# A change to a kernel

A Trainium2 kernel in raw Bass. Each change is traced through the code before it is run; then its result is given, and at the end why.

## The inputs

From the reference program:

~~~python
kernel_name = 'mk_recurrent_d2_jaxref_r8_3e0e69'
~~~

The reference program's inputs, by name, type and shape:

~~~text
L0_attn_x: float32 [8, 512, 128]
L0_attn_Wq: float32 [128, 128]
L0_attn_bq: float32 [128]
L0_attn_Wk: float32 [128, 128]
L0_attn_bk: float32 [128]
L0_attn_Wv: float32 [128, 128]
L0_attn_bv: float32 [128]
L0_attn_Wo: float32 [128, 128]
L0_attn_bo: float32 [128]
L0_ffn_ln_w: float32 [128]
L0_ffn_ln_b: float32 [128]
L0_ffn_router_w: float32 [128, 8]
L0_ffn_gate_w: float32 [8, 128, 256]
L0_ffn_up_w: float32 [8, 128, 256]
L0_ffn_down_w: float32 [8, 256, 128]
L0_ffn_sh_gate: float32 [128, 256]
L0_ffn_sh_up: float32 [128, 256]
L0_ffn_sh_down: float32 [256, 128]
L1_attn_W_in: float32 [128, 256]
L1_attn_conv_w: float32 [256, 1, 4]
L1_attn_conv_b: float32 [256]
L1_attn_W_x: float32 [256, 40]
L1_attn_W_dt: float32 [8, 256]
L1_attn_b_dt: float32 [256]
L1_attn_A_log: float32 [256, 16]
L1_attn_D: float32 [256]
L1_attn_W_out: float32 [256, 128]
L1_ffn_w_gate: int32 [384, 128]
L1_ffn_w_up: int32 [384, 128]
L1_ffn_w_down: int32 [128, 384]
~~~

## The kernel

This version passes the check below. Parts that the changes do not touch are left out, as marked.

~~~python
import concourse.bass as bass
from concourse import mybir
from contextlib import ExitStack
def attention_moe_mamba_ffn(nc, t, out):
    fp32 = mybir.dt.float32
    i32 = mybir.dt.int32
    u32 = mybir.dt.uint32
    ALU = mybir.AluOpType
    ACT = mybir.ActivationFunctionType
    X = mybir.AxisListType.X
    ds = bass.ds
    P = 128
    NB, L, D = t["x"].shape
    TPB = L // P
    NT = NB * TPB
# ... lines 16 to 21 left out
    KH = DI // P
# ... lines 23 to 31 left out
    with ctx:
        def sb(name, shape, dt=fp32):
            return ctx.enter_context(nc.sbuf_tensor(name, shape, dt))
        def sem(name):
            return ctx.enter_context(nc.semaphore(name))
# ... lines 37 to 50 left out
        psum = ctx.enter_context(nc.psum_tensor("psum", [P, 8, 512], fp32))
# ... lines 52 to 90 left out
        s_passed = sem("waits_passed")
        def alone(eng):
            eng.sem_inc(s_passed, 1)
        s_w = sem("weights_loaded")
        s_we = sem("attention_and_expert_weights_loaded")
        s_lw = sem("layer1_weights_loaded")
        s_x = [sem(f"x_loaded_{i}") for i in range(NB)]
        s_amin = sem("p4_A_bounded")
        s_aexp = sem("p4_A_exp")
# ... lines 100 to 113 left out
        with ExitStack() as ph:
# ... lines 115 to 130 left out
            first = sb1("first", [P, NT])
# ... lines 132 to 142 left out
            S = {n: sem("p1_" + n) for n in
                 ("xn", "z", "xT_ps", "zT_ps", "xnT", "nfT", "vo_ps", "vo", "logit_ps", "top", "half", "score",
                  "nf_ps", "xs")}
            s_dve = sem("p1_dve_step")
            s_var = sem("p1_variance_ready")
            s_std = sem("p1_std_ready")
            s_eps = sem("p1_eps_set")
            s_rs = sem("p1_rstd_ready")
            s_zero = sem("p1_zeros_ready")
            s_zd = sem("p1_slots_zeroed")
            s_ids = sem("p1_row_numbers_ready")
            s_ones = sem("p1_bv_ones")
            s_bvb = sem("p1_bv_broadcast")
            s_wvo = sem("p1_wvo_ps")
            s_wvo_sb = sem("p1_wvo_sb")
            s_vob = sem("p1_vo_bias_ready")
            s_oh = sem("p2_onehot_ready")
            s_cnt = sem("p2_counts_ps")
# ... lines 161 to 168 left out
            def _(sp):
                for b in range(NB):
                    sp.dma_start(x_all[:, b * TPB:(b + 1) * TPB, :],
                                 t["x"][b].rearrange("(j p) d -> p j d", p=P)).then_inc(s_x[b], 16)
                sp.wait_ge(s_w, 16 * 12)
                for dst, src in [(WqT[:, :], t["WqT"]), (WkT[:, :], t["WkT"]),
# ... lines 175 to 180 left out
                    sp.dma_start(dst, src).then_inc(s_we, 16)
                sp.wait_ge(s_ids, 1)
                z4 = xs_dram.rearrange("(a p r) d -> a p (r d)", a=4, p=P)
                for a in range(4):
                    sp.dma_start(z4[a], zeros[:, :, :].rearrange("p r e -> p (r e)")).then_inc(s_zd, 16)
                sp.wait_ge(s_zd, 64)
# ... lines 187 to 253 left out
            def _(act):
# ... lines 255 to 265 left out
                def turned_z(b):
                    act.wait_ge(S["zT_ps"], b + 1)
                    nc.scalar.activation(nfT_all[:, b * L:(b + 1) * L], bank[bZ[b % 2]], ACT.Identity,
                                         bias=cols[:, 3:4], scale=cols[:, 2:3]).then_inc(S["nfT"], 1)
# ... lines 270 to 282 left out
                nc.scalar.activation(std[:, 0, :], sumsq[:, :], ACT.Sqrt, bias=eps[:, 0:1], scale=1.0 / D)\
# ... lines 284 to 287 left out
                nc.scalar.activation(std[:, 1, :], tmp[:, :], ACT.Sqrt, bias=eps[:, 0:1], scale=1.0 / D)\
# ... lines 289 to 300 left out
            def _(dve):
# ... lines 302 to 384 left out
                link(nc.vector.tensor_reduce(first[:, :], eq[:, :, :], X, ALU.min))
                link(nc.vector.tensor_tensor(onehot[:, :, :], first[:, None, :].to_broadcast([P, NE, NT]),
# ... lines 387 to 416 left out
        with ExitStack() as ph:
# ... lines 418 to 437 left out
            S = {n: sem("p3_" + n) for n in names}
            s_sc = sem("p3_scattered")
            s_cr = sem("p3_credits_given")
            def at(b, n, c):
                return (b + 1) * names[n] + c
# ... lines 443 to 452 left out
            E = {n: sem("p4_" + n) for n in ("xT_ps", "xT", "gu_ps", "th", "ha", "hm", "hT_ps", "hT", "y_ps", "y")}
            s_in = [sem(f"p4_slots_loaded_{i}") for i in range(XN)]
            s_out = [sem(f"p4_rows_sent_{i}") for i in range(UN)]
# ... lines 456 to 461 left out
            def _(sp):
                kh = "(h p) a -> p h a"
                with nc.allow_non_contiguous_dma("columns of small vectors"):
                    for dst, src in [(W_in[:, :], t["W_in"]),
# ... lines 466 to 472 left out
                        sp.dma_start(dst, src).then_inc(s_lw, 16)
                sp.wait_ge(S["k_ps"], at(NB - 1, "k_ps", 1))
                sp.wait_ge(s_sc, NT * 16)
                for u in range(XN):
                    sp.dma_start(xs_t[:, u, :], slots(xs_dram, u)).then_inc(s_in[u], 16)
                sp.wait_ge(S["shg_ps"], at(NB - 1, "shg_ps", KI))
                sp.dma_start(taps_b, t["conv_w"].rearrange("c k -> (c k)").rearrange("(a n) -> a n", a=1)
                             .to_broadcast([P, TAPS * DI])).then_inc(s_lw, 16)
                for dst, src in [(wi[:, 0:HID], t["wg"]), (wi[:, HID:2 * HID], t["wu"]),
                                 (wi[:, 2 * HID:3 * HID].rearrange("p (k d) -> p k d", d=D),
                                  t["wd"].rearrange("(k p) d -> p k d", p=P))]:
                    sp.dma_start(dst, src).then_inc(s_lw, 16)
                for u in range(SLOT_TILES - XN):
                    sp.wait_ge(E["xT_ps"], u + 1)
                    sp.wait_ge(s_out[u % UN], 16 * (u // UN + 1))
                    sp.dma_start(xs_t[:, u % XN, :], slots(xs_dram, u + XN)).then_inc(s_in[u % XN], 16)
# ... lines 489 to 505 left out
            def _(pe):
# ... lines 507 to 529 left out
                    def w(n, c):
                        pe.wait_ge(S[n], at(b, n, c))
# ... lines 532 to 593 left out
                def up(u):
# ... lines 595 to 599 left out
                    alone(pe)
                    nc.tensor.matmul(bank[2 + u % 2], xT[:, u % 2, :], gud_flat[:, ds(expert[u], 2 * I)],
                                     start=True, stop=True).then_inc(E["gu_ps"], 1)
                def turn_h(u):
# ... lines 604 to 606 left out
                    elif u == 1:
# ... lines 608 to 614 left out
                def dn(u):
# ... lines 616 to 618 left out
                    elif u == 1:
                        pe.wait_ge(S["res"], at(NB - 1, "res", 1))
                    alone(pe)
# ... lines 622 to 644 left out
            def _(act):
                def keys(b):
                    act.wait_ge(S["k_ps"], at(b, "k_ps", 1))
                    act.wait_ge(S["s_ps"], at(b, "s_ps", 0))
                    nc.scalar.activation(k_w[:, :], bank[6], ACT.Identity, bias=cols[:, 1:2]).then_inc(S["k_sb"], 1)
# ... lines 650 to 659 left out
                def round_(b, more):
                    def w(n, c):
                        act.wait_ge(S[n], at(b, n, c))
                    def probs(j):
# ... lines 664 to 667 left out
                        nc.scalar.activation(PR[:, j % 2, :], W[:, j % 2, :], ACT.Exp, bias=nbias[:, j:j + 1],
# ... lines 669 to 729 left out
            def _(dve):
# ... lines 731 to 744 left out
                def round_(b, first, more):
                    def w(n, c):
                        dve.wait_ge(S[n], at(b, n, c))
# ... lines 748 to 779 left out
                    if not first:
                        inverse(b - 1)
                    shared(0)
                    if not first:
# ... lines 784 to 816 left out
                def layer1_weights(k):
# ... lines 818 to 821 left out
                    elif k < 5:
# ... lines 823 to 826 left out
                    elif k < 7:
                        h = k - 5
                        nc.vector.tensor_scalar(W_outD[:, h, :], W_out[:, h, :], Dcol[:, h:h + 1], None, ALU.mult)
                    elif k < 10:
                        m = slice((k - 7) * 2 * P, (k - 6) * 2 * P)
                        nc.vector.tensor_scalar(wgu[:, m], wi[:, m], DEQUANT, None, ALU.mult)
                    elif k == 10:
                        nc.vector.tensor_scalar(wd[:, :, :].rearrange("p k d -> p (k d)"), wi[:, 2 * HID:3 * HID],
                                                0.5 * DEQUANT, None, ALU.mult)
                    elif k == 11:
# ... lines 837 to 844 left out
        with ExitStack() as ph:
# ... lines 846 to 849 left out
            RA = 2
            ON_ACT = (5, 7, 9, 15)
            ON_DVE = tuple(n for n in range(NS) if n not in ON_ACT)
            Bbc = attn_all[:, :, :].rearrange("p j d -> p (j d)").rearrange("p (n l) -> p n l", l=L)
            Bbc2 = nf_all[:, :, :].rearrange("p j d -> p (j d)").rearrange("p (n l) -> p n l", l=L)
            def B_pair(q):
                half = Bbc2 if q < NP // 2 else Bbc
                m = (2 * q) % (NS // 2)
                return half[:, m:m + 2, :]
            hring = xnT_all[:, :].rearrange("p (r n l) -> p r n l", n=2, l=L)
            dbx = nfT_all[:, :].rearrange("p (r n l) -> p r n l", n=2, l=L)
            dA = psum[:, 0:2 * RA, :].rearrange("p (r n) l -> p r n l", n=2)
            tc_ = sb6("tconv", [P, KH, L])
            xv = sb6("xv", [P, KH, L])
            tf = sb6("tf", [P, L])
            fa = sb6("fa", [P, L])
            hff = sb6("hff", [P, KF, L])
            ssmT = sb6("ssmT", [P, L])
            Cc = sb6("Cc", [P, 2, TPB, NS])
            tg = sb6("tg", [P, L])
            G1 = sb6("G1", [P, 2, L])
            ab = sb6("ab", [P, KH, L])
            rl = sb6("rl", [P, KH, L])
            lg = sb6("lg", [P, KH, L])
            e1 = sb6("e1", [P, KH, L])
            delta = sb6("delta", [P, 2, KH, L])
            du = sb6("du", [P, 2, KH, L])
            acc = sb6("acc", [P, 2, TPB, D])
            skip_sb = sb6("skip_sb", [P, 2, TPB, D])
            ts = sb6("ts", [P, len(ON_ACT), TPB, D])
            accP = sb6("accP", [P, TPB, D])
            ow = sb6("ow", [P, TPB, D])
            GROUPS = ((0,), (1, 2), (3, 4, 5, 6, 7))
            mean1 = sb6("mean1", [P, NT])
            var1 = sb6("var1", [P, NT])
            tmp1 = sb6("tmp1", [P, NT])
            std1 = sb6("std1", [P, NT])
            rs1 = sb6("rs1", [P, NT])
            eps1 = sb6("eps1", [P, 1])
            over = xnT_all[:, :]
            g_w = over[:, 4 * L:6 * L].rearrange("p (r l) -> p r l", l=L)
            sg = over[:, 6 * L:8 * L].rearrange("p (r l) -> p r l", l=L)
            xn1 = ts
            F = {n: sem("p5_" + n) for n in ("col", "si", "sg", "x1", "bn", "mv", "var", "std", "rs", "xn", "xT_ps", "xT")}
            s_moe = [sem(f"p5_gathered_{i}") for i in range(2)]
            s_set = sem("p6_zeros_set")
# ... lines 896 to 901 stand in the diff
                     "ts": len(ON_ACT), "accP": len(ON_ACT),
                     "dA": 2 * NP, "dbx": 2 * NP, "scan": 2 * NP, "G": NS, "acc": len(ON_DVE) * TPB, "os": 1, "og": 1, "ow": 1}
            S = {n: sem("p6_" + n) for n in names}
            def at(b, n, c):
                return (b + 2) * names[n] + c
            bM, Gb = (4, 5), (6, 7)
            def drained(eng, b, n):
                if n < 0:
                    b, n = b - 1, n + NS
                if n in ON_ACT:
                    eng.wait_ge(S["ts"], at(b, "ts", ON_ACT.index(n) + 1))
                else:
                    eng.wait_ge(S["acc"], at(b, "acc", (ON_DVE.index(n) + 1) * TPB))
            def rounds(eng, round_):
                round_(-1, 1, scan=False, prep=True, ahead=True, end=False)
                round_(0, 0, scan=True, prep=True, ahead=True, end=False)
                with eng.Fori(0, (NB - 4) // 2) as r:
                    round_(r * 2 + 1, 1, scan=True, prep=True, ahead=True, end=True)
                    round_(r * 2 + 2, 0, scan=True, prep=True, ahead=True, end=True)
                round_(NB - 3, 1, scan=True, prep=True, ahead=True, end=True)
                round_(NB - 2, 0, scan=True, prep=True, ahead=False, end=True)
                round_(NB - 1, 1, scan=True, prep=False, ahead=False, end=True)
                round_(NB, 0, scan=False, prep=False, ahead=False, end=True)
            block = ph.enter_context(nc.Block())
            @block.sync
            def _(sp):
                def round_(b, p, scan, prep, ahead, end):
                    if prep:
                        sp.wait_ge(S["ssm"], at(b + 1, "ssm", 1))
                        alone(sp)
                        sp.dma_start(bt_dram[ds(b + 1, 1)].rearrange("a n l -> (a n) l"), ssmT[RDT:RDT + NS, :])\
                            .then_inc(s_bst, 16)
                    if end:
                        sp.wait_ge(S["ow"], at(b - 1, "ow", 1))
                        alone(sp)
                        sp.dma_start(out[ds(b - 1, 1)].rearrange("a (j p) d -> p (a j) d", p=P), ow[:, :, :])\
                            .then_inc(s_o, 16)
                    if prep:
                        sp.wait_ge(s_bst, (b + 3) * 16)
                        alone(sp)
                        for q in range(NP):
                            if not scan and q == NP // 2:
                                sp.wait_ge(F["sg"], NB)
                            sp.wait_ge(S["dbx"], at(b, "dbx", 2 * q + 2))
                            alone(sp)
                            sp.dma_start(B_pair(q), bt_dram[ds(b + 1, 1), 2 * q:2 * q + 2, :].to_broadcast([P, 2, L]))\
                                .then_inc(s_bld[q], 16)
                rounds(sp, round_)
                sp.wait_ge(s_o, 16 * (NB + 1))
            @block.gpsimd
            def _(pool):
                for n, per in names.items():
                    pool.sem_inc(S[n], 2 * per)
                pool.sem_inc(s_bst, 16)
                pool.sem_inc(s_o, 16)
                for b in range(NB):
                    if b >= 2:
                        pool.wait_ge(s_moe[b % 2], 16 * (b // 2))
                    pool.dma_start(res_all[:, b * TPB:(b + 1) * TPB, :],
                                   moe_dram[b * L:(b + 1) * L, :].rearrange("(j p) d -> p j d", p=P),
                                   accum_op=ALU.add).then_inc(s_moe[b % 2], 16)
                def round_(b, p, scan, prep, ahead, end):
                    def w(n, c):
                        pool.wait_ge(S[n], at(b + 1, n, c))
                    def sum_scaled(c, i):
                        pool.wait_ge(S["ts"], at(c, "ts", i + 1))
                        pool.wait_ge(S["accP"], at(c, "accP", i if i > 1 else 0))
                        if i == 1:
                            pool.wait_ge(S["og"], at(c - 1, "og", 1))
                        nc.gpsimd.tensor_tensor(accP[:, :, :], ts[:, 0, :, :] if i == 1 else accP[:, :, :],
                                                ts[:, i, :, :], ALU.add).then_inc(S["accP"], 2 if i == 1 else 1)
                    def output():
                        pool.wait_ge(S["acc"], at(b - 1, "acc", len(ON_DVE) * TPB))
                        pool.wait_ge(S["accP"], at(b - 1, "accP", len(ON_ACT)))
                        pool.wait_ge(s_o, b * 16)
                        nc.gpsimd.tensor_tensor(ow[:, :, :], acc[:, 1 - p, :, :], accP[:, :, :], ALU.add)\
                            .then_inc(S["os"], 1)
                        pool.wait_ge(S["os"], at(b - 1, "os", 1))
                        pool.wait_ge(S["G1"], at(b - 1, "G1", 1))
                        nc.gpsimd.tensor_tensor(ow[:, :, :], ow[:, :, :],
                                                G1[:, 1 - p, :].rearrange("p (j d) -> p j d", d=D),
                                                ALU.mult).then_inc(S["og"], 1)
                        pool.wait_ge(S["og"], at(b - 1, "og", 1))
                        nc.gpsimd.tensor_tensor(ow[:, :, :], ow[:, :, :], x_all[:, ds((b - 1) * TPB, TPB), :], ALU.add)\
                            .then_inc(S["ow"], 1)
# ... lines 987 to 1008 stand in the diff
                            .then_inc(S["du"], 1)
                    if scan:
                        pool.wait_ge(S["du"], at(b, "du", 1))
                        for q in range(NP):
                            if q == 1 and end:
                                sum_scaled(b - 1, 2)
# ... lines 1015 to 1027 stand in the diff
                                i = 2 * q + h
                                pool.wait_ge(S["scan"], at(b, "scan", i + 1 - R))
                                nc.gpsimd.tensor_tensor(dbx[:, i % R, :, :], B_pair(q),
                                                        du[:, p, h:h + 1, :].to_broadcast([P, 2, L]), ALU.mult)\
                                    .then_inc(S["dbx"], 1)
                        if prep:
                            drives()
                    elif end:
                        sum_scaled(b - 1, 2)
                        sum_scaled(b - 1, 3)
                        output()
                rounds(pool, round_)
            @block.tensor
            def _(pe):
                def mm(o, l, r, start=True, stop=True):
                    return nc.tensor.matmul(o, l, r, start=start, stop=stop)
                def x_in(c, h):
                    if h == 0:
                        pe.wait_ge(S["hf"], at(c - 1, "hf", 0))
                    else:
                        pe.wait_ge(S["G1"], at(c - 1, "G1", 0))
                    for d in range(TAPS):
                        ins = mm(bank[bM[h]][:, d:L], W_taps[:, TAPS - 1 - d, h * P:(h + 1) * P],
                                 xn1T_all[:, ds(c * L, L - d)], d == 0, d == TAPS - 1)
                    ins.then_inc(S["xv_ps"], 1)
                def round_(b, p, scan, prep, ahead, end):
                    bS, bC, bD = (bM[1], bM[1], bM) if scan else (0, 1, (2, 3))
                    def w(n, c):
                        pe.wait_ge(S[n], at(b + 1, n, c))
                    def project(n):
                        if not scan:
                            return
                        q = n // 2
                        pe.wait_ge(S["scan"], at(b, "scan", 2 * q + 2))
                        drained(pe, b, n - 2)
                        for j in range(TPB):
                            for h in range(KH):
                                ins = mm(bank[Gb[n % 2]][:, j * P:(j + 1) * P],
                                         hring[:, (2 * q + h) % R, n % 2, j * P:(j + 1) * P], W_out[:, h, :],
                                         h == 0, h == KH - 1)
                        ins.then_inc(S["G"], 1)
                    def ffn_up(k):
                        if prep:
                            w("rl", KH)
                        else:
                            pe.wait_ge(S["G1"], at(b, "G1", 0))
                        pe.wait_ge(S["hf"], at(b, "hf", k))
                        mm(bank[bM[0]], wgu[:, k * P:(k + 1) * P], xn1T_all[:, ds(b * L, L)])
                        mm(bank[bM[1]], wgu[:, HID + k * P:HID + (k + 1) * P], xn1T_all[:, ds(b * L, L)])\
                            .then_inc(S["ff_ps"], 1)
                    def ssm():
                        w("xv", KH)
                        for h in range(KH):
                            ins = mm(bank[bM[0]][0:RX, :], W_x[:, h, :], xv[:, h, :], h == 0, h == KH - 1)
                        ins.then_inc(S["ssm_ps"], 1)
                    def C_rows():
                        w("ssm", 1)
                        if scan:
                            w("acc0", 1)
                        for j in range(TPB):
                            ins = nc.tensor.transpose(bank[bC][:, j * P:(j + 1) * P],
                                                      ssmT[:, j * P:(j + 1) * P], ident)
                        ins.then_inc(S["C_ps"], 1)
                    def dt(h):
                        w("ssm", 1)
                        if h and scan:
                            w("C", 1)
                        mm(bank[bD[h]], W_dt[:, h * P:(h + 1) * P], ssmT[:, :]).then_inc(S["dt_ps"], 1)
                    def skip():
                        for j in range(TPB):
                            for h in range(KH):
                                ins = mm(bank[bS][:, j * P:(j + 1) * P], xv[:, h, j * P:(j + 1) * P],
                                         W_outD[:, h, :], h == 0, h == KH - 1)
                        ins.then_inc(S["acc_ps"], 1)
                    def ffn_down():
                        pe.wait_ge(S["hf"], at(b, "hf", KF))
                        for j in range(TPB):
                            for k in range(KF):
                                ins = mm(bank[bM[1]][:, j * P:(j + 1) * P], hff[:, k, j * P:(j + 1) * P], wd[:, k, :],
                                         k == 0, k == KF - 1)
                        ins.then_inc(S["dn_ps"], 1)
                    def first_preparation():
                        ssm()
                        dt(0)
                        dt(1)
                        turn(1)
                        turn(2)
                        skip()
# ... lines 1116 to 1124 stand in the diff
                    if scan and prep and not end:
                        pe.wait_ge(F["xT"], NB)
                    if prep and not scan:
                        first_preparation()
                        return
                    for q in range(NP):
                        if q:
                            project(2 * q - 2)
                            project(2 * q - 1)
                        if prep:
                            if q == 0:
                                ssm()
                                skip()
                            elif q == 1:
                                C_rows()
                                dt(0)
                                dt(1)
                        if scan:
                            if 2 <= q < 5:
                                ffn_up(q - 2)
                            elif q == 5:
                                ffn_down()
                        if q >= 6 and ahead:
                            x_in(b + 2, q - 6)
                    project(NS - 2)
                    project(NS - 1)
                def turn(i):
                    pe.wait_ge(F["xn"], i + 1)
                    if i >= 2:
                        pe.wait_ge(F["xT"], i - 1)
                    for j in range(TPB):
                        ins = nc.tensor.transpose(bank[Gb[i % 2]][:, j * P:(j + 1) * P], xn1[:, i % 4, j, :], ident)
                    ins.then_inc(F["xT_ps"], 1)
                pe.wait_ge(s_set, 1)
                turn(0)
                pe.wait_ge(F["xT"], 1)
                x_in(0, 0)
                x_in(0, 1)
                rounds(pe, round_)
# ... lines 1164 to 1172 stand in the diff
                        for k in range(2):
                            ins = nc.scalar.activation(dA[:, i % RA, k, 1:L], delta[:, p, h, 1:L], ACT.Exp,
                                                       scale=A[:, h, 2 * q + k:2 * q + k + 1])
                        ins.then_inc(S["dA"], 1)
                def gates(i):
                    act.wait_ge(s_moe[i % 2], 16 * (i // 2 + 1))
                    if i >= 2:
                        act.wait_ge(F["sg"], i - 1)
                    nc.scalar.activation(g_w[:, i % 2, :], res_all[:, i * TPB:(i + 1) * TPB, :]
                                         .rearrange("p j d -> p (j d)"), ACT.Silu).then_inc(F["si"], 1)
                def roots(g):
                    act.wait_ge(F["var"], g + 1)
                    c = slice(GROUPS[g][0] * TPB, (GROUPS[g][-1] + 1) * TPB)
                    nc.scalar.activation(std1[:, c], var1[:, c], ACT.Sqrt, bias=eps1[:, 0:1], scale=1.0 / D).then_inc(F["std"], 1)
                def turned(i):
                    act.wait_ge(F["xT_ps"], i + 1)
                    nc.scalar.activation(xn1T_all[:, i * L:(i + 1) * L], bank[Gb[i % 2]], ACT.Copy).then_inc(F["xT"], 1)
                def conv_silu(c, h):
                    act.wait_ge(S["xv_ps"], at(c, "xv_ps", h + 1))
                    act.wait_ge(S["xv"], at(c, "xv", h + 1 - KH))
                    nc.scalar.activation(tc_[:, h, :], bank[bM[h]], ACT.Tanh, bias=convb[:, h:h + 1])\
                        .then_inc(S["tc"], 1)
                    act.wait_ge(S["tc"], at(c, "tc", h + 1))
                    nc.scalar.activation(bank[bM[h]], bank[bM[h]], ACT.Identity, bias=convb[:, h:h + 1])\
                        .then_inc(S["yh"], 1)
                def scale_state(c, p, i):
                    n = ON_ACT[i]
                    act.wait_ge(S["G"], at(c, "G", n + 1))
                    act.wait_ge(S["C"], at(c, "C", 1))
                    act.wait_ge(S["accP"], at(c, "accP", max(i, 1) + 1 - len(ON_ACT)))
                    for j in range(TPB):
                        ins = nc.scalar.activation(ts[:, i, j, :], bank[Gb[n % 2]][:, j * P:(j + 1) * P], ACT.Copy,
                                                   scale=Cc[:, p, j, n:n + 1])
                    ins.then_inc(S["ts"], 1)
                def round_(b, p, scan, prep, ahead, end):
                    bS, bC, bD = (bM[1], bM[1], bM) if scan else (0, 1, (2, 3))
                    def w(n, c):
                        act.wait_ge(S[n], at(b + 1, n, c))
                    def ffn_tanh(k):
                        act.wait_ge(S["ff_ps"], at(b, "ff_ps", k + 1))
                        act.wait_ge(S["fa"], at(b, "fa", k))
                        nc.scalar.activation(tf[:, :], bank[bM[0]], ACT.Tanh, scale=0.5).then_inc(S["tf"], 1)
                    def ssm_out():
                        w("ssm_ps", 1)
                        w("dt_ps", 0)
                        act.wait_ge(s_bst, (b + 2) * 16)
                        nc.scalar.activation(ssmT[0:RX, :], bank[bM[0]][0:RX, :], ACT.Copy).then_inc(S["ssm"], 1)
                    def C_out():
                        w("C_ps", 1)
                        drained(act, b - 1, NS - 1)
                        drained(act, b - 1, NS - 2)
                        nc.scalar.activation(Cc[:, 1 - p, :, :],
# ... lines 1225 to 1235 stand in the diff
                    def exp_neg():
                        w("rl", KH)
# ... lines 1238 to 1248 stand in the diff
                        nc.scalar.activation(e1[:, :, :], e1[:, :, :], ACT.Identity, bias=1.0, scale=-1.0)\
                            .then_inc(S["e1"], 1)
                    def skip_out():
                        w("acc_ps", 1)
                        act.wait_ge(S["acc"], at(b - 1, "acc", TPB))
                        nc.scalar.activation(skip_sb[:, 1 - p, :, :], bank[bS].rearrange("p (j d) -> p j d", d=D),
                                             ACT.Copy)\
                            .then_inc(S["acc0"], 1)
                    def gate_tanh():
                        act.wait_ge(S["dn_ps"], at(b, "dn_ps", 1))
                        act.wait_ge(S["G1"], at(b, "G1", 0))
                        nc.scalar.activation(tg[:, :], bank[bM[1]], ACT.Tanh).then_inc(S["tg"], 1)
                    def first_preparation():
                        ssm_out()
                        abs_relu(0)
                        abs_relu(1)
                        exp_neg()
# ... lines 1266 to 1281 stand in the diff
                    if prep and not scan:
                        first_preparation()
                        return
                    for q in range(NP):
                        if scan and q + 1 < NP:
                            decays(b, p, q + 1)
                        if q == 0 and end:
                            scale_state(b - 1, 1 - p, 3)
                        if scan and 3 <= q < 6:
                            scale_state(b, p, q - 3)
                        if scan and 2 <= q < 5:
                            ffn_tanh(q - 2)
                        if scan and q == 5:
                            gate_tanh()
                        if not prep:
                            continue
                        if q == 0:
                            ssm_out()
                            skip_out()
                        elif q == 1:
                            C_out()
                            abs_relu(0)
                            abs_relu(1)
                            exp_neg()
                        elif q == 2:
                            ln_one_plus()
                        elif q == 3:
                            one_plus()
                            one_minus()
                        elif q == 6 and ahead:
                            conv_silu(b + 2, 0)
                        elif q == 7:
                            decays(b + 1, 1 - p, 0)
                            if ahead:
                                conv_silu(b + 2, 1)
                gates(0)
                roots(0)
                gates(1)
                turned(0)
                gates(2)
                gates(3)
                gates(4)
                conv_silu(0, 0)
                gates(5)
                conv_silu(0, 1)
# ... lines 1327 to 1331 left out
            def _(dve):
# ... lines 1333 to 1378 left out
                def round_(b, p, scan, prep, ahead, end):
                    def w(n, c):
                        dve.wait_ge(S[n], at(b + 1, n, c))
                    def ws(n, c):
                        dve.wait_ge(S[n], at(b, n, c))
                    def scans(q):
                        if not scan:
                            return
                        for h in range(KH):
                            i = 2 * q + h
                            ws("dA", i + 1)
                            ws("dbx", i + 1)
                            ws("G", 2 * (q + 1 - 2))
                            nc.vector.tensor_tensor_scan(hring[:, i % R, :, :].rearrange("p n l -> p (n l)"),
                                                         dA[:, i % RA, :, :].rearrange("p n l -> p (n l)"),
                                                         dbx[:, i % R, :, :].rearrange("p n l -> p (n l)"),
                                                         0.0, ALU.mult, ALU.add).then_inc(S["scan"], 1)
# ... lines 1396 to 1409 left out
                    def conv_gate(h):
                        if h == 0:
                            w("acc_ps", 0)
                            w("du", 0)
                        w("yh", h + 1)
                        nc.vector.scalar_tensor_tensor(xv[:, h, :], tc_[:, h, :], 1.0, bank[bM[h]],
                                                       ALU.add, ALU.mult).then_inc(S["xv"], 1)
                    def first_columns():
                        w("C", 1)
                        w("acc0", 1)
                        w("rl", KH)
                        nc.vector.memset(dA[:, :, :, 0:1], 0.0).then_inc(F["col"], 1)
                    def softplus_high():
                        w("lg", 1)
                        w("rl", KH)
                        nc.vector.tensor_tensor(lg[:, :, :], lg[:, :, :], rl[:, :, :], ALU.add).then_inc(S["sp"], 1)
                    def softplus_low():
                        w("e1", 1)
                        nc.vector.tensor_tensor(e1[:, :, :], ab[:, :, :], e1[:, :, :], ALU.add).then_inc(S["corr"], 1)
                    def deltas():
                        w("sp", 1)
                        w("corr", 1)
                        nc.vector.tensor_tensor(delta[:, 1 - p, :, :], e1[:, :, :], lg[:, :, :], ALU.add)\
                            .then_inc(S["delta"], 1)
                    def drives():
                        w("delta", 1)
                        nc.vector.tensor_tensor(du[:, 1 - p, :, :], delta[:, 1 - p, :, :], xv[:, :, :], ALU.mult)\
                            .then_inc(S["du"], 1)
                    def ffn_hidden(k):
                        ws("tf", k + 1)
                        ws("hf", k)
                        nc.vector.scalar_tensor_tensor(fa[:, :], tf[:, :], 1.0, bank[bM[0]], ALU.add, ALU.mult)\
                            .then_inc(S["fa"], 1)
                        ws("fa", k + 1)
                        ws("dn_ps", 0)
                        nc.vector.scalar_tensor_tensor(hff[:, k, :], fa[:, :], 0.5, bank[bM[1]], ALU.mult, ALU.mult)\
                            .then_inc(S["hf"], 1)
                    def gate():
                        ws("tg", 1)
                        dve.wait_ge(S["og"], at(b - 1, "og", 0))
                        nc.vector.scalar_tensor_tensor(G1[:, p, :], tg[:, :], 1.0, bank[bM[1]], ALU.add, ALU.mult)\
                            .then_inc(S["G1"], 1)
                    def first_preparation():
                        conv_gate(0)
                        residual(4)
                        conv_gate(1)
                        residual(5)
                        norms(1)
# ... lines 1458 to 1466 stand in the diff
                    if prep and not scan:
                        first_preparation()
                        return
                    for q in range(NP):
                        scans(q)
                        if scan and 3 <= q < 6:
                            ffn_hidden(q - 3)
                        if q == 0:
                            if prep:
                                conv_gate(0)
                                conv_gate(1)
                            if end:
                                for m in (NS - 2, NS - 1):
                                    if m in ON_DVE:
                                        add_state(b - 1, 1 - p, m)
                        elif scan:
                            for m in (2 * q - 2, 2 * q - 1):
                                if m in ON_DVE:
                                    add_state(b, p, m)
                        if scan and q == 6:
                            gate()
                residual(0)
                moments(0)
                norms(0)
                residual(1)
                residual(2)
                moments(1)
                residual(3)
                rounds(dve, round_)
_RENAME = {"x": "L0_attn_x", "Wv": "L0_attn_Wv", "bq": "L0_attn_bq", "bk": "L0_attn_bk", "bv": "L0_attn_bv",
           "bo": "L0_attn_bo", "ln_w": "L0_ffn_ln_w", "ln_b": "L0_ffn_ln_b", "router": "L0_ffn_router_w",
           "gate": "L0_ffn_gate_w", "up": "L0_ffn_up_w", "down": "L0_ffn_down_w", "sh_gate": "L0_ffn_sh_gate",
           "sh_up": "L0_ffn_sh_up", "sh_down": "L0_ffn_sh_down", "W_in": "L1_attn_W_in", "conv_b": "L1_attn_conv_b",
           "W_x": "L1_attn_W_x", "W_dt": "L1_attn_W_dt", "b_dt": "L1_attn_b_dt", "A_log": "L1_attn_A_log",
           "D": "L1_attn_D", "W_out": "L1_attn_W_out"}
_TRANSPOSED = {"WqT": "L0_attn_Wq", "WkT": "L0_attn_Wk", "WoT": "L0_attn_Wo", "wg": "L1_ffn_w_gate",
               "wu": "L1_ffn_w_up", "wd": "L1_ffn_w_down"}
def _shape_constants(tiles, experts):
    import numpy as np
    p = np.arange(128)
    over = np.ones((128, 1), np.float32)
    parts = [np.eye(128), (p[:, None] < p[None, :]), np.ones((128, 128)), over * (128 * np.arange(tiles)),
             over * np.arange(tiles + experts), over * (np.arange(experts) - experts)]
    return np.ascontiguousarray(np.concatenate([a.astype(np.float32) for a in parts], axis=1))
# ... lines 1511 to 1527 left out
~~~

## The check

Each version is built for the chip and then run in the instruction-level simulator with its race detector on. The run must end, and the outputs must be finite and agree with the reference within bounds. A version can fail by a data race, a semaphore race, a deadlock, NaN or inf, wrong values, a read of memory that it has not written, or a refusal by the build. The simulator fills memory that was never written with NaN and refuses most reads of bytes that still belong to an earlier tile.

## Change 1, to the kernel above

~~~diff
--- before.py
+++ after.py
@@ -896,6 +896,7 @@
             s_bst = sem("p6_B_stored")
             s_bld = [sem(f"p6_B_loaded_{q}") for q in range(NP)]
             s_o = sem("p6_out_stored")
+            s_sp = sem("p6_softplus_summed")
             names = {"xv_ps": KH, "yh": KH, "tc": KH, "xv": KH, "ff_ps": KF, "tf": KF, "fa": KF, "hf": KF,
                      "ssm_ps": 1, "ssm": 1, "C_ps": 1, "C": 1, "dn_ps": 1, "tg": 1, "G1": 1, "dt_ps": KH, "rl": KH,
                      "ey": 1, "lg": 1, "e1": 1, "corr": 1, "sp": 1, "delta": 1, "du": 1, "acc_ps": 1, "acc0": 1, "t": 1,
@@ -987,22 +988,19 @@
                     def softplus_high():
                         w("lg", 1)
                         w("rl", KH)
-                        w("delta", 0)
                         alone(pool)
-                        nc.gpsimd.tensor_tensor(lg[:, :, :], lg[:, :, :], rl[:, :, :], ALU.add).then_inc(S["sp"], 1)
+                        pool.dma_start(delta[:, 1 - p, :, :], rl[:, :, :], accum_op=ALU.add).then_inc(s_sp, 16)
                     def softplus_low():
                         w("e1", 1)
-                        nc.gpsimd.tensor_tensor(e1[:, :, :], ab[:, :, :], e1[:, :, :], ALU.add)\
-                            .then_inc(S["corr"], 1)
+                        alone(pool)
+                        pool.dma_start(e1[:, :, :], ab[:, :, :], accum_op=ALU.add).then_inc(s_sp, 16)
                     def deltas():
-                        w("sp", 1)
-                        w("corr", 1)
-                        pool.wait_ge(S["dA"], at(b, "dA", 0))
-                        pool.wait_ge(S["du"], at(b, "du", 0))
-                        nc.gpsimd.tensor_tensor(delta[:, 1 - p, :, :], e1[:, :, :], lg[:, :, :], ALU.add)\
-                            .then_inc(S["delta"], 1)
+                        pool.wait_ge(s_sp, b * 48 + 32)
+                        alone(pool)
+                        pool.dma_start(delta[:, 1 - p, :, :], e1[:, :, :], accum_op=ALU.add).then_inc(s_sp, 16)
                     def drives():
-                        w("delta", 1)
+                        pool.wait_ge(s_sp, (b + 1) * 48)
+                        alone(pool)
                         w("xv", KH)
                         pool.wait_ge(S["dbx"], at(b, "dbx", 0))
                         nc.gpsimd.tensor_tensor(du[:, 1 - p, :, :], delta[:, 1 - p, :, :], xv[:, :, :], ALU.mult)\
@@ -1015,13 +1013,13 @@
                             if q == 3 and end:
                                 sum_scaled(b - 1, 3)
                                 output()
+                            if q == 4 and prep:
+                                softplus_high()
                             if q == 5 and prep:
-                                softplus_high()
+                                softplus_low()
                             if q == 6 and prep:
-                                softplus_low()
+                                deltas()
                             if q == 7:
-                                if prep:
-                                    deltas()
                                 sum_scaled(b, 1)
                             pool.wait_ge(s_bld[q], (b + 1) * 16)
                             for h in range(KH):
@@ -1116,9 +1114,9 @@
                         C_rows()
                         pe.wait_ge(F["xT"], 2)
                         x_in(b + 2, 0)
-                        x_in(b + 2, 1)
                         turn(3)
                         turn(4)
+                        x_in(b + 2, 1)
                         turn(5)
                         turn(6)
                         turn(7)
@@ -1164,9 +1162,11 @@
             @block.scalar
             def _(act):
                 nc.scalar.activation(std1[:, 0:1], b_dt[:, 0:1], ACT.Silu)
-                def decays(b, p, q):
-                    if q == 0:
+                def decays(b, p, q, first=False):
+                    if q == 0 and first:
                         act.wait_ge(S["delta"], at(b, "delta", 1))
+                    elif q == 0:
+                        act.wait_ge(s_sp, b * 48)
                     for h in range(KH):
                         i = 2 * q + h
                         act.wait_ge(S["scan"], at(b, "scan", i + 1 - RA))
@@ -1225,11 +1225,15 @@
                                              bank[bC].rearrange("p (j n) -> p j n", n=P)
                                              [:, :, RDT + NS:RX], ACT.Copy)\
                             .then_inc(S["C"], 1)
+                    def taken():
+                        if end:
+                            act.wait_ge(s_sp, b * 48)
+                        elif scan:
+                            act.wait_ge(S["delta"], at(0, "delta", 1))
                     def abs_relu(h):
                         w("dt_ps", h + 1)
-                        w("corr", 0)
                         w("lg", 0)
-                        w("delta", 0)
+                        taken()
                         nc.scalar.activation(ab[:, h, :], bank[bD[h]], ACT.Abs, bias=b_dt[:, h:h + 1])
                         nc.scalar.activation(rl[:, h, :], bank[bD[h]], ACT.Relu, bias=b_dt[:, h:h + 1])\
                             .then_inc(S["rl"], 1)
@@ -1238,11 +1242,11 @@
                         nc.scalar.activation(ab[:, :, :], ab[:, :, :], ACT.Exp, scale=-1.0).then_inc(S["ey"], 1)
                     def ln_one_plus():
                         w("ey", 1)
-                        w("delta", 0)
-                        nc.scalar.activation(lg[:, :, :], ab[:, :, :], ACT.Ln, bias=1.0).then_inc(S["lg"], 1)
+                        taken()
+                        nc.scalar.activation(delta[:, 1 - p, :, :] if scan else lg[:, :, :], ab[:, :, :], ACT.Ln, bias=1.0).then_inc(S["lg"], 1)
                     def one_plus():
                         w("ey", 1)
-                        w("delta", 0)
+                        taken()
                         nc.scalar.activation(e1[:, :, :], ab[:, :, :], ACT.Identity, bias=1.0).then_inc(S["t"], 1)
                     def one_minus():
                         w("t", 1)
@@ -1266,16 +1270,16 @@
                         ln_one_plus()
                         one_plus()
                         one_minus()
+                        skip_out()
+                        C_out()
                         turned(1)
                         turned(2)
-                        skip_out()
-                        C_out()
                         roots(2)
-                        decays(b + 1, 1 - p, 0)
+                        decays(b + 1, 1 - p, 0, True)
                         conv_silu(b + 2, 0)
-                        conv_silu(b + 2, 1)
                         turned(3)
                         turned(4)
+                        conv_silu(b + 2, 1)
                         turned(5)
                         turned(6)
                         turned(7)
@@ -1458,9 +1462,9 @@
                         residual(6)
                         residual(7)
                         moments(2)
-                        first_columns()
                         softplus_high()
                         softplus_low()
+                        first_columns()
                         deltas()
                         drives()
                         norms(2)
~~~

### Trace

1. Hunks in order.
 - a) New semaphore `s_sp`.
 - b) Pool's `softplus_high`, `softplus_low` and `deltas` become accumulating DMAs on `delta[1-p]` and `e1`, each adding 16 to `s_sp`. `drives` waits on `s_sp`.
 - c) Pool calls them at q = 4, 5, 6 instead of 5, 6, 7.
 - d) PE's first preparation moves `x_in(1, 1)` after `turn(4)`.
 - e) `decays` gets `first` and otherwise waits `s_sp >= b*48`.
 - f) ACT gets `taken()`, and `ln_one_plus` writes `delta[:, 1 - p]` when `scan`.
 - g) ACT's first preparation moves `skip_out`, `C_out` and `conv_silu(1, 1)`.
 - h) DVE's `first_columns` moves after `softplus_low`.

2. Counting `s_sp`. Round -1 has `scan=False`, so DVE prepares it and `s_sp` stays 0. In round 0 Pool issues two DMAs, waits `0*48 + 32`, issues the third and waits 48. Round 1 waits 80, then 96. Round NB-2 ends at (NB-1)*48, and round NB-1 has no prep. Consumers: `decays(b + 1, 1 - p, 0)` in round 0 waits 1*48 = 48, and in round NB-2 waits (NB-1)*48. These match.

3. Can different increments meet one wait? Two DMAs share the semaphore in flight, which the DMA page of the Trainium skill warns about when a wait can be filled by the later one. Here the only wait while both fly is for both full amounts, 32, and the third is issued after it. The next round's first DMA follows `drives`' wait for (b+1)*48. ACT's `one_plus` may test b*48 while round b's first DMA is landing, but b*48 was reached before that DMA was issued. No ambiguous wait appears.

4. Leftover waits on `S["delta"]`, `S["sp"]`, `S["corr"]`. They now rise only in round -1. The credits are 2, and DVE makes 3. `at(0, "delta", 1)` = 3, used by `decays(..., True)` and by `taken()` in round 0. DVE's `w("delta", 1)` at b = -1 is also 3. Printed code has no later wait on the three. Any in omitted lines cannot be judged.

5. Does ACT overwrite `ab`, `rl`, `e1` under a DMA? In round b ≥ 1 `taken()` waits `s_sp >= b*48`, so all three DMAs of round b-1 have landed, including the reads of `rl`, `ab`, `e1`. In round 0 the previous reader is DVE; its `deltas` waited `sp` and `corr` and its completion gives count 3. In round -1 there is no earlier reader in this phase. `abs_relu`, `ln_one_plus` and `one_plus` all call it. Ordered.

6. The new write: ACT's Ln into `delta[:, 1 - p]` at q = 2. Who last touched this half?
 - Its accumulations were in round b-2, covered by b*48.
 - `drives` of round b-2 read it. In round b ACT has already run `decays(b, p, 3)`, with i = 7 waiting scan 6 of round b. That needs `dbx` of round b, issued by Pool after its own `du` wait for round b-1's `drives`, itself later than round b-2's. For round 1 the reader was DVE's `drives` in round -1, covered by Pool's `du` wait in round 0.
 - `decays` of round b-1 read it on ACT itself. Scan 6 of round b implies all of round b-1's scans, and each waited for its `dA`. Complete.
 The removed waits on `dA` and `du` are therefore replaced by this chain. Round b's own decays and `drives` of round b-1 use the half `p`, which is disjoint.

7. The accumulations. `softplus_high` waits `lg` (the Ln has completed) and `rl`, then adds `rl` to Ln. `softplus_low` waits `e1`, signalled by `one_minus`, then adds `ab` to `e1`. These touch separate destinations. `deltas` adds `e1` after both landed. An accumulate reads its destination and writes later, but no other access to those bytes is in flight: PE never touches them, and ACT's next read and Pool's `drives` wait for (b+1)*48. The value is (ln + relu) + correction, the same sum as before. In round -1 Ln goes to `lg`, which DVE's `softplus_high` reads. In no scan round does anything printed read `lg`.

8. Legality. Accumulate belongs to GpSimd's queue, and these are issued by `pool`. Both sides are fp32 SBUF tiles of shape [P, KH, L] with partitions in dim 0. No PSUM, no cast and no repeated destination element occurs. Register expressions such as `b*48` have the form of `(b + 3) * 16`. The semaphore total cannot be formed from the printed lines; growth is one.

9. Does the earlier Pool position deadlock? Pool at q = 4 has issued `dbx` 1 to 8.
 - It waits `lg` from ACT q = 2, which needs scan 6 and `ffn_tanh(0)`. That needs `ff_ps` 1 from PE q = 2 after `project(3)`, scan 4 and DVE's state 1. All need at most `dbx` 6.
 - Pool at q = 5 has issued 10 and waits `e1`, from ACT q = 3. That needs `decays(b, p, 4)` (i = 9, scan 8, `dbx` 8), `scale_state` 0 (G 6, scan 6) and, since `ffn_tanh(1)` is at q = 3, `ff_ps` 2 after DVE's `ffn_hidden(0)` following `scans(3)`, which needs `dbx` 8.
 - Pool at q = 6 waits only for its own DMAs.
 - ACT at q = 1 waits b*48, from Pool's previous round. No cycle.

10. First preparation. PE: ssm, dt, turn 1, turn 2, skip, C_rows, wait xT 2, x_in(1,0), turn 3, turn 4, x_in(1,1), turn 5.
 - ACT's `skip_out` before `turned(1)`: skip follows turn 2, which needs xT ≥ 1 (turned 0) and xn 3 from DVE's `norms(1)`. It does not need turned 1. `C_out` needs only `C_rows`.
 - After turned 1 and 2, `x_in(1,0)` passes; `conv_silu(1,0)` follows.
 - turn 3 needs xn 4 from `norms(2)`, after DVE's `drives`; ACT's `roots(2)` precedes `decays`. turn 4 needs xT 3, given by turned 2. ACT runs turned 3 and 4, then `conv_silu(1,1)`, which needs x_in(1,1), placed after turn 4. turn 5 needs xT 4, already given. The bodies of `norms` and the place of `roots(1)` are left out.
 - Banks: x_in(1,1) writes bank 5, whose DVE reader finished (`w("xv", KH)` in `ssm`). The turns use banks 6 and 7.

11. `first_columns` later. It writes column 0 of banks 0 to 3. Its waits `C`, `acc0` and `rl` cover ACT's reads of banks 1, 0 and 2/3. The softplus steps before it need `lg` and `e1`, which ACT makes before `skip_out`, so nothing circles. ACT's first `decays` into bank 0 waits `delta`, issued by DVE after the memset. The skill calls VectorE's queue strict FIFO and says the next op starts only when the pipe is empty, so the memset is over when `delta` counts. `scans(0)` reads column 0 only after that same chain through `dA`.

12. Weighing. No fault was found. The riskiest new access is ACT's Ln into `delta[:, 1 - p]`, closed by `act.wait_ge(s_sp, b * 48)` together with the scan wait in `decays`. Remaining doubt lies in omitted lines and in how the detector treats the memset-before-`delta` order. The forecast is a pass.

Verdict before the run: it passes the check (chance of passing: 80 in 100).

### Result

The version passed the check.

## Why change 1 passed

A near version deadlocked:

~~~text
DeadlockException: Deadlock detected!
simulate(): machine quiescent with 5 timeline(s) still parked — deadlock:
  The program has branches, so an instruction said to be still to come may never run.
  Core 0: ACT is stuck at I-7038 (EventSemaphore, just before kernel.py:1238): p6_corr (Sem236) is 3 and must be >= 4. Everything found on this core that adds to it has run; DVE I-7870 (TensorTensor, kernel.py:1433) is the last in program order.
[cut]
~~~

From that version to this one:

~~~diff
--- before.py
+++ after.py
@@ -1233,5 +1233,4 @@
                     def abs_relu(h):
                         w("dt_ps", h + 1)
-                        w("corr", 0)
                         w("lg", 0)
                         taken()
~~~

The likeliest break is a wait left on a counter that the change stops feeding. In scan rounds Pool's `softplus_low` no longer adds to `S["corr"]`; it is now a DMA with `.then_inc(s_sp, 16)`. What still adds to `corr` is the opening credit, `pool.sem_inc(S[n], 2 * per)` = 2, and DVE's one `softplus_low` in round -1, for 3 in all.

The near version keeps `w("corr", 0)` in `abs_relu`. It means `at(b + 1, "corr", 0)` = b + 3, so round 0 needs 3 and passes, while round 1 needs 4. The message shows exactly this: ACT holds at `p6_corr (Sem236) is 3 and must be >= 4`, with DVE I-7870 the last that adds to it. The rule comes from the code and the message: a wait must not ask for more than all increments give.

This version drops the line. `taken()` carries the ordering: `act.wait_ge(s_sp, b * 48)` from round 1 on (three DMAs of 16 per earlier scan round), and `act.wait_ge(S["delta"], at(0, "delta", 1))` = 3 in round 0. Each is met only after the previous softplus is finished, so `ab`, `rl` and `e1` are free. The DMA page's rule, that data has landed only at the full increment, supports the sum of 48.

The trace in hindsight. The forecast was right. Steps 2, 4 and 5 decide it: `s_sp` totals match, `delta`, `sp` and `corr` end at 3, and `taken()` orders the reuse. Step 4 did not name the deleted `w("corr", 0)`, the line the near run turns on.

Step 11 is too wide where it repeats, without its exception, the skill's statement that the next op waits for an empty pipe; its conclusion, "so the memset is over when `delta` counts", follows from the strict FIFO it also cites. The VectorE page qualifies that statement: it calls the drain "not a data-visibility fence" and says an op that is not held starts earlier.

Steps 4 and 10 rest partly on left-out lines. The result settles, for the simulator, step 4's doubt about hidden waits and the deadlock doubts of steps 9 and 10.

To carry over. When a producer is moved from one semaphore to another for the later rounds only, total what the old semaphore can still reach, credits included, and check every remaining wait on it in every round after the last increment.
